# A change to a kernel

A Trainium2 kernel in raw Bass for eight cores. Each change is traced through the code before it is run; then its result is given, and at the end why.

## The inputs

From the reference program:

~~~python
kernel_name = 'mk_seq_preln_d1_jaxref_1024_ba9121'
def setup_inputs(seed: int = 0):
    np.random.seed(seed)
    _w = jnp.asarray
    def _L0_attn_setup():
        import jax, jax.numpy as jnp
        import numpy as np
        EPS = 1e-08
        def elu_feature_map(x):
            return jax.nn.elu(x) + 1.0
        key = jax.random.key(seed)
        ks = jax.random.split(key, 5)
        B, S, D = (2, 4096, 1024)
        scale = 1.0 / np.sqrt(D).astype(np.float32)
        x = jax.random.normal(ks[0], (B, S, D), dtype=jnp.float32)
        Wq = jax.random.normal(ks[1], (D, D), dtype=jnp.float32) * scale
        Wk = jax.random.normal(ks[2], (D, D), dtype=jnp.float32) * scale
        Wv = jax.random.normal(ks[3], (D, D), dtype=jnp.float32) * scale
        Wo = jax.random.normal(ks[4], (D, D), dtype=jnp.float32) * scale
        return {'x': x, 'Wq': Wq, 'Wk': Wk, 'Wv': Wv, 'Wo': Wo}
    _L0_attn_in = _L0_attn_setup()
    def _L0_ffn_setup():
        import jax, jax.numpy as jnp
        import numpy as np
        DIM, E, K, H = (1024, 8, 2, 4096)
        key = jax.random.key(seed)
        ks = jax.random.split(key, 5)
        s_in = 1.0 / np.sqrt(DIM)
        s_h = 1.0 / np.sqrt(H)
        return {'x': jax.random.normal(ks[0], (4, 2048, DIM), dtype=jnp.float32), 'Wr': jax.random.normal(ks[1], (DIM, E), dtype=jnp.float32) * s_in, 'W1': jax.random.normal(ks[2], (E, DIM, H), dtype=jnp.float32) * s_in, 'b1': jnp.zeros((E, H), dtype=jnp.float32), 'W2': jax.random.normal(ks[3], (E, H, DIM), dtype=jnp.float32) * s_h, 'b2': jnp.zeros((E, DIM), dtype=jnp.float32)}
    _L0_ffn_in = _L0_ffn_setup()
    _d = {
        "L0_attn_x": _L0_attn_in["x"],
        "L0_attn_Wq": _L0_attn_in["Wq"],
        "L0_attn_Wk": _L0_attn_in["Wk"],
        "L0_attn_Wv": _L0_attn_in["Wv"],
        "L0_attn_Wo": _L0_attn_in["Wo"],
        "L0_ffn_Wr": _L0_ffn_in["Wr"],
        "L0_ffn_W1": _L0_ffn_in["W1"],
        "L0_ffn_b1": _L0_ffn_in["b1"],
        "L0_ffn_W2": _L0_ffn_in["W2"],
        "L0_ffn_b2": _L0_ffn_in["b2"],
    }
    _x0 = _d["L0_attn_x"]
    _d["L0_attn_x"] = jax.random.normal(jax.random.fold_in(jax.random.key(seed), 1), (4, 4096, 1024), dtype=_x0.dtype)
    del _x0
    return _d
~~~

## The kernel

This version passes the check below. Parts that the changes do not touch are left out, as marked.

~~~python
import contextlib
import numpy as np
import concourse.bass as bass
import concourse.mybir as mybir
from concourse import bacc
from concourse.bass_utils import run_bass_kernel_spmd
F32 = mybir.dt.float32
BF16 = mybir.dt.bfloat16
U32 = mybir.dt.uint32
AF = mybir.ActivationFunctionType
ALU = mybir.AluOpType
AX = mybir.AxisListType
LN_EPS = 1e-5
ATTN_EPS = 1e-8
D, T, HID, E = 1024, 2048, 4096, 8
KC = D // 128
# ... lines 17 to 34 stand in the diff
    x_all = dram("x_all", [2 * NP, 128, D])
    wqkvo = dram("wqkvo", [4, KC, 128, D])
    w12 = dram("w12", [E * HC * 128, 2 * D])
    b12 = dram("b12", [E * 128, 64])
    wr_in = dram("wr_in", [128, KC, 8])
    cst_in = dram("cst_in", [128, C_ALL])
# ... lines 41 to 44 left out
    tab0 = dram("tab0", [BS, ROWW], U32)
    y = dram("y", [TR, D], F32, "ExternalOutput")
    tab = dram("tab", [TABR, ROWW], U32, "Internal")
    xn2 = dram("xn2", [TR, 2 * D], BF16, "Internal")
    es = contextlib.ExitStack()
    sbuf = lambda name, shape, dt=F32: es.enter_context(nc.sbuf_tensor(name, shape, dt))
    sem = lambda name: nc.alloc_semaphore(name=name)
    sems = lambda name, n: [nc.alloc_semaphore(name=f"{name}{i}") for i in range(n)]
    cst = sbuf("cst", [128, C_ALL])
    idf = sbuf("idf", [128, 128])
    idb = sbuf("idb", [128, 128], BF16)
    um = sbuf("um", [128, 128])
    slt = sbuf("slt", [128, 128], BF16)
    one = sbuf("one", [128, 128], BF16)
    wrhl = sbuf("wrhl", [128, KC, 16], BF16)
    bst = sbuf("bst", [128, 4, 6])
    mom = sbuf("mom", [128, 2, 12])
    lgt = sbuf("lgt", [128, 8, 8])
    rsc = sbuf("rsc", [128, 12])
    mbf = sbuf("mbf", [128, 8], BF16)
    base = sbuf("base", [128, 8])
    posu = sbuf("posu", [128, 2, 2], U32)
    trow = sbuf("trow", [128, 2, 2, ROWW], U32)
    den = sbuf("den", [128, 2, 8])
    gate = cst[:, C_GATE:C_GATE + 1]
    iop = cst[:, C_IOP:C_IOP + 1]
    aes = contextlib.ExitStack()
    asb = lambda name, shape, dt=F32: aes.enter_context(nc.sbuf_tensor(name, shape, dt))
    wkv = asb("wkv", [128, 2, 2, KC, D], BF16)
    wqo = asb("wqo", [128, 2, 2, KC, D], BF16)
    xr = asb("xr", [128, 3, D])
    xn = asb("xn", [128, D])
    xhl = asb("xhl", [128, 2, D], BF16)
    xT = asb("xT", [128, 2, KC, 128], BF16)
    qtm = asb("qtm", [128, D])
    ktm = asb("ktm", [128, D])
# ... lines 81 to 86 left out
    ahl = asb("ahl", [128, 2, D], BF16)
    aT = asb("aT", [128, 2, KC, 128], BF16)
    x2hl = asb("x2hl", [128, 2, D], BF16)
    x2T = asb("x2T", [128, 2, KC, 128], BF16)
    aes.close()
    att = qtm
    xTa = am[:, 0:8, :].rearrange("p h t -> p (h t)").bitcast(BF16).rearrange("p (a k t) -> p a k t", a=2, k=KC)
    zero = am[:, 8:16, :].rearrange("p h t -> p (h t)")
    wqo_f = wqo[:, :, :, :, :].rearrange("p a b k d -> p (a b k d)").bitcast(F32)
    wrf = x2T[:, 0, 0, :].bitcast(F32).rearrange("p (k e) -> p k e", k=KC)
    stq = [x2hl[:, :, :].rearrange("p a d -> p (a d)").bitcast(F32),
           x2T[:, :, :, :].rearrange("p a k t -> p (a k t)").bitcast(F32)]
# ... lines 99 to 122 stand in the diff
    d_const, v_setup, a_setup = sem("d_const"), sem("v_setup"), sem("a_setup")
    d_x = sems("d_x", 3)
    d_kv = sems("d_kv", 2 * KC)
    d_qo = sems("d_qo", 2)
    d_ys = sems("d_ys", 3)
    d_xn, d_zero, d_tab0 = sem("d_xn"), sem("d_zero"), sem("d_tab0")
    a_wh, v_wl = sem("a_wh"), sem("v_wl")
    v_var, a_sd, v_xn = sem("v_var"), sem("a_sd"), sem("v_xn")
    v_var2, a_sd2, v_xn2 = sem("v_var2"), sem("a_sd2"), sem("v_xn2")
    a_xh, v_xl, p_xt, a_xT, v_xT = (sem(n) for n in ("a_xh", "v_xl", "p_xt", "a_xT", "v_xT"))
    p_elu, a_exp, v_elu = sem("p_elu"), sem("a_exp"), sem("v_elu")
    p_v, a_v, v_ones = sem("p_v"), sem("a_v"), sem("v_ones")
    p_st, a_S = sem("p_st"), sem("a_S")
    p_qt, a_qT, v_qT = sem("p_qt"), sem("a_qT"), sem("v_qT")
    p_kt, a_kT, v_kT = sem("p_kt"), sem("a_kT"), sem("v_kT")
    p_sc, v_mk = sem("p_sc"), sem("v_mk")
    p_ou, v_ou = sem("p_ou"), sem("v_ou")
    a_ah, v_al, p_at, a_aT, v_aT = (sem(n) for n in ("a_ah", "v_al", "p_at", "a_aT", "v_aT"))
    p_wo, v_wo = sem("p_wo"), sem("v_wo")
    a_x2h, v_x2l, p_x2t, a_x2T, v_x2T = (sem(n) for n in ("a_x2h", "v_x2l", "p_x2t", "a_x2T", "v_x2T"))
    p_rl, v_rl, v_dif, a_e2, v_M = (sem(n) for n in ("p_rl", "v_rl", "v_dif", "a_e2", "v_M"))
    p_rk, v_rk, v_row = sem("p_rk"), sem("v_rk"), sem("v_row")
    d_sc = sems("d_sc", 2)
    v_chain, v_exp, v_map = sem("v_chain"), sem("v_exp"), sem("v_map")
    d_tb, d_bb, d_xg = sem("d_tb"), sem("d_bb"), sem("d_xg")
# ... lines 148 to 160 stand in the diff
            def proj(bank, xt, w, h, first=None):
                for k in range(KC):
                    if first is not None:
                        pe.wait_ge(a_wh, first + k + 1)
                        pe.wait_ge(v_wl, first + k + 1)
                    for a, b in ((0, 0), (0, 1), (1, 0)):
                        i = pe.matmul(pb[bank][:, :], xt[:, a, k, :], w[:, b, k, h * 512:(h + 1) * 512],
                                      start=(k == 0 and a + b == 0), stop=(k == KC - 1 and a == 1))
                return i
            def flips(bank, src):
                for k in range(KC):
                    i = pe.transpose(ph[bank][:, k * 128:(k + 1) * 128], src[:, k * 128:(k + 1) * 128], idb[:, :])
                return i
            def flips4(bank, src):
                for k in range(4):
                    i = pe.transpose(pb[bank][:, k * 128:(k + 1) * 128], src[:, k * 128:(k + 1) * 128], idf[:, :])
# ... lines 177 to 182 left out
            def state(i):
# ... lines 184 to 188 left out
                for hp in range(HP):
                    for r in range(2):
                        h = 2 * hp + r
                        m = pe.matmul(pb[hp // 4][64 * r:64 * r + 64, (hp % 4) * 65:(hp % 4) * 65 + 65],
                                      ktm[:, h * 64:(h + 1) * 64], vau[:, h, :],
                                      start=(i == 0 and hp % 4 == 0), stop=(i == 2 * NP - 1),
                                      skip_group_check=True)
# ... lines 196 to 224 left out
            def ranks():
                pe.matmul(pb[7][:, 0:8], slt[:, :], mbf[:, :], start=True, stop=True)
                pe.matmul(pb[7][:, 8:16], one[:, :], mbf[:, :], start=True, stop=True).then_inc(p_rk, 1)
# ... lines 228 to 247 left out
            for c in range(NP + 1):
                n0 = n_elu(c)
                live, prev, two = c < NP, c >= 1, c >= 2
# ... lines 251 to 344 left out
                if two:
                    pe.wait_ge(v_M, c - 1)
                    if not live:
# ... lines 348 to 355 left out
            pe.wait_ge(a_x2T, NP)
            pe.wait_ge(v_x2T, NP)
            pe.wait_ge(v_rl, NP - 1)
            logits()
            pe.wait_ge(v_M, NP)
# ... lines 361 to 373 stand in the diff
            pe.reg_mov(unit, 1)
# ... lines 375 to 457 stand in the diff
                act.activation(dst, src, AF.Copy).then_inc(a_wh, 1)
            def expo(bank, n):
                act.wait_ge(p_elu, n + 1)
                if n >= 2:
                    act.wait_ge(v_elu, n - 1)
                act.activation(et[:, n % 2, :], pb[bank][:, :], AF.Exp).then_inc(a_exp, 1)
            def v_evac(bank, n, scale):
                h = n % 2
                act.wait_ge(p_v, n + 1)
                act.activation(vau[:, 8 * h:8 * h + 8, 0:64], pb[bank][:, :].rearrange("p (h e) -> p h e", h=8),
                               AF.Copy, scale=scale).then_inc(a_v, 1)
# ... lines 469 to 471 left out
            def hi1(g):
# ... lines 473 to 475 left out
                act.activation(xhl[:, 0, :], xn[:, :], AF.Copy).then_inc(a_xh, 1)
            def xT_evac(g, bank):
# ... lines 478 to 480 left out
                act.activation(xTbuf(g)[:, 0], ph[bank].rearrange("p (k t) -> p k t", k=KC), AF.Copy).then_inc(a_xT, 1)
            def copy_state():
                for i in range(2):
                    for r in range(2):
                        rows = slice(64 * r, 64 * r + 64)
                        a = act.activation(sbd[rows, 4 * i:4 * i + 4, 65 * r:65 * r + 65],
                                           pb[i][rows, 0:260].rearrange("p (h e) -> p h e", h=4), AF.Copy)
                a.then_inc(a_S, 1)
            act.wait_ge(d_const, 96)
            act.activation(wrhl[:, :, 0:8], wrf[:, :, :], AF.Copy).then_inc(a_setup, 1)
# ... lines 491 to 512 left out
            for c in range(NP + 1):
                n0 = n_elu(c)
                live, prev, two = c < NP, c >= 1, c >= 2
# ... lines 516 to 521 left out
                if prev:
# ... lines 523 to 525 left out
                    act.activation(aT[:, 0], ph[6].rearrange("p (k t) -> p k t", k=KC), AF.Copy).then_inc(a_aT, 1)
                if live:
# ... lines 528 to 535 left out
                    act.activation(qT[:, 0:4, :], pb[6][:, :].rearrange("p (k t) -> p k t", k=4),
                                   AF.Copy).then_inc(a_qT, 1)
                    v_evac(2, 2 * NP + 2 * c, 1.0)
                    act.wait_ge(p_kt, 2 * c + 1)
                    act.activation(kT[:, 0:4, :], pb[6][:, :].rearrange("p (k t) -> p k t", k=4),
                                   AF.Copy).then_inc(a_kT, 1)
                if two:
# ... lines 543 to 545 left out
                    act.activation(x2T[:, 0], ph[4].rearrange("p (k t) -> p k t", k=KC), AF.Copy).then_inc(a_x2T, 1)
                if live:
# ... lines 548 to 553 left out
                if prev:
# ... lines 555 to 560 left out
                    act.activation(x2hl[:, 0, :], xn[:, :], AF.Copy).then_inc(a_x2h, 1)
                if live:
# ... lines 563 to 566 left out
                    act.activation(ahl[:, 0, :], att[:, :], AF.Copy).then_inc(a_ah, 1)
            act.wait_ge(p_x2t, 2 * NP - 1)
            act.activation(x2T[:, 0], ph[4].rearrange("p (k t) -> p k t", k=KC), AF.Copy).then_inc(a_x2T, 1)
            act.wait_ge(v_dif, NP)
            act.activation(rsc[:, 3:4], rsc[:, 2:3], AF.Exp).then_inc(a_e2, 1)
# ... lines 572 to 621 stand in the diff
            def landed(i):
                chain[0] += 1
                i.then_inc(v_chain, 1)
                dve.wait_ge(v_chain, chain[0])
            def norm(src, s, sv, sd, sx, n):
                m = lambda a: mom[:, s, a:a + 1]
                dve.bn_stats(bst[:, 2 * s, :], src[:, 0:512])
                landed(dve.bn_stats(bst[:, 2 * s + 1, :], src[:, 512:1024]))
# ... lines 630 to 634 left out
                for it in range(2):
                    landed(dve.tensor_scalar(m(5), m(col), m(2), m(col), ALU.mult, ALU.mult))
                    landed(dve.tensor_scalar(m(6), m(5), -0.5, 1.5, ALU.mult, ALU.add))
                    landed(dve.tensor_mul(m(7 + it), m(col), m(6)))
                    col = 7 + it
                dve.tensor_scalar(xn[:, :], src, m(0), m(col), ALU.subtract, ALU.mult).then_inc(sx, 1)
# ... lines 641 to 648 left out
            def xT_evac(g, bank):
# ... lines 650 to 652 left out
                dve.tensor_copy(xTbuf(g)[:, 1], ph[bank].rearrange("p (k t) -> p k t", k=KC)).then_inc(v_xT, 1)
            def split(dst_l, dst_h, src, n):
                dve.wait_ge(a_wh, n + 1)
                dve.tensor_sub(dst_l, src, dst_h).then_inc(v_wl, 1)
            def elu(bank, n, dst):
                dve.wait_ge(a_exp, n + 1)
                landed(dve.tensor_scalar_min(et[:, n % 2, :], et[:, n % 2, :], 1.0))
                dve.scalar_tensor_tensor(dst, pb[bank][:, :], 0.0, et[:, n % 2, :], ALU.max,
                                         ALU.add).then_inc(v_elu, 1)
            def x2_evac(c):
# ... lines 663 to 665 left out
                dve.tensor_copy(x2T[:, 1], ph[5].rearrange("p (k t) -> p k t", k=KC)).then_inc(v_x2T, 1)
# ... lines 667 to 696 left out
            def place(c):
# ... lines 698 to 701 left out
                landed(dve.tensor_add(L(4), base[:, :], pb[7][:, 0:8]))
                landed(dve.tensor_add(L(4), L(4), cst[:, C_OFF:C_OFF + 8]))
                landed(dve.tensor_add(base[:, :], base[:, :], pb[7][:, 8:16]))
# ... lines 705 to 707 left out
                dve.reduce_sum(R(8), L(5), axis=AX.X)
                landed(dve.reduce_sum(R(9), L(6), axis=AX.X))
# ... lines 710 to 715 left out
            dve.tensor_copy(idb[:, :], idf[:, :])
            dve.tensor_copy(vau[:, :, 64:65], gate.rearrange("p (a b) -> p a b", a=1).to_broadcast([128, NH, 1]))
# ... lines 718 to 723 left out
            for t in range(2 * KC):
                split(wkv[:, t // KC, 1, t % KC, :], wkv[:, t // KC, 0, t % KC, :], wqo_f[:, t * D:(t + 1) * D], t)
                if t == 3:
                    xT_evac(0, 7)
            for p in range(NP):
                norm1(p + 1)
                if p >= 1:
                    dve.wait_ge(p_st, p)
                elu(2, 2 * p, ktm[:, 0:512])
                lo1(p + 1)
# ... lines 734 to 740 stand in the diff
                live, prev, two = c < NP, c >= 1, c >= 2
                if live:
                    if prev:
                        dve.wait_ge(a_ah, c)
# ... lines 745 to 749 left out
                if prev:
# ... lines 751 to 753 left out
                    dve.tensor_copy(aT[:, 1], ph[7].rearrange("p (k t) -> p k t", k=KC)).then_inc(v_aT, 1)
                if live:
# ... lines 756 to 765 left out
                    dve.tensor_copy(qT[:, 4:8, :], pb[7][:, :].rearrange("p (k t) -> p k t", k=4)).then_inc(v_qT, 1)
                    dve.wait_ge(p_kt, 2 * c + 2)
                    dve.tensor_copy(kT[:, 4:8, :], pb[7][:, :].rearrange("p (k t) -> p k t", k=4)).then_inc(v_kT, 1)
# ... lines 769 to 771 left out
                def add_wo(h):
                    s = (NP + c - 1) % 3
                    cols = slice(h * 512, (h + 1) * 512)
                    dve.wait_ge(p_wo, 2 * (c - 1) + h + 1)
                    dve.tensor_add(xr[:, s, cols], xr[:, s, cols], pb[4 + h][:, :]).then_inc(v_wo, 1)
# ... lines 777 to 789 left out
                if live:
# ... lines 791 to 798 left out
                if live:
                    for i, hps in enumerate(((0, 1, 2), (3, 4, 5), (6, 7))):
                        n = 2 * len(hps)
                        o = pb[4 + i][:, 0:65 * n].rearrange("p (h e) -> p h e", h=n)
# ... lines 803 to 805 left out
                        dve.tensor_mul(att[:, hps[0] * 128:(hps[-1] + 1) * 128].rearrange("p (h e) -> p h e", h=n),
                                       o[:, :, 0:64],
                                       den[:, 1, 0:n].rearrange("p (h e) -> p h e", e=1).to_broadcast([128, n, 64])
# ... lines 809 to 814 left out
            top2(NP - 1)
            place(NP - 1)
            kk = lambda a, n: cst[:, a:a + n]
            row8 = lambda ap: ap.rearrange("p (e k) -> p e k", e=1).to_broadcast([128, 8, 8])
# ... lines 819 to 825 stand in the diff
                                      nbe[:, 7:8, 0:8].to_broadcast([128, NB, 8])))
                landed(dve.reduce_sum(B(dst), mpw[:, :, :], axis=AX.X))
                landed(dve.tensor_scalar_add(B(dst), B(dst), nbe[:, vec, 0:1]))
            dve.wait_ge(a_S, NP)
            for i in range(2):
                dve.memset(pb[i][:, :], 0.0)
# ... lines 832 to 834 left out
            landed(dve.tensor_tensor(mpe[:, :, :], col8(V(0)), row8(kk(C_K256, 8)), ALU.is_gt))
            landed(dve.reduce_sum(V(1), mpe[:, :, :], axis=AX.X))
            landed(dve.reduce_sum(nbe[:, 7, 0:1], V(1), axis=AX.X))
            landed(dve.tensor_scalar(nbe[:, 7, 1:2], nbe[:, 7, 0:1], -1.0, float(NB), ALU.mult, ALU.add))
# ... lines 839 to 841 left out
            landed(dve.scalar_tensor_tensor(V(4), kk(C_REV, 8), 2.0 ** -12, V(4), ALU.mult, ALU.add))
            landed(dve.tensor_tensor(mpe[:, :, :], row8(V(4)), col8(V(4)), ALU.is_gt))
            landed(dve.reduce_sum(V(5), mpe[:, :, :], axis=AX.X))
            landed(dve.scalar_tensor_tensor(V(1), V(5), nbe[:, 7, 1:2], V(1), ALU.is_lt, ALU.add))
# ... lines 846 to 851 left out
            landed(dve.tensor_mul(mpe[:, :, :], row8(V(1)), kk(C_LINC, 64).rearrange("p (e k) -> p e k", e=8)))
            landed(dve.reduce_sum(V(6), mpe[:, :, :], axis=AX.X))
            landed(dve.tensor_tensor(mp8[:, :, :], nbe[:, 6:7, 0:8].to_broadcast([128, NB, 8]),
                                     kk(C_BIO, NB).rearrange("p (b e) -> p b e", e=1).to_broadcast([128, NB, 8]),
                                     ALU.is_le))
            landed(dve.reduce_sum(B(0), mp8[:, :, :], axis=AX.X))
            landed(dve.tensor_mul(mpw[:, :, :], mp8[:, :, :], nbe[:, 1:2, 0:8].to_broadcast([128, NB, 8])))
            landed(dve.reduce_sum(B(1), mpw[:, :, :], axis=AX.X))
            landed(dve.tensor_scalar(B(4), B(0), float(HC * 128), iop, ALU.mult, ALU.add))
            landed(dve.tensor_tensor(wix[:, :, :], B(4).rearrange("p (b m) -> p b m", m=1).to_broadcast([128, NB, HC]),
                                     kk(C_M128, HC).rearrange("p (b m) -> p b m", b=1).to_broadcast([128, NB, HC]), ALU.add))
            landed(dve.tensor_scalar(bix[:, :], B(0), 128.0, iop, ALU.mult, ALU.add))
# ... lines 864 to 866 left out
            landed(dve.tensor_sub(B(1), kk(C_BIO, NB), B(1)))
            landed(dve.tensor_mul(B(1), B(1), B(2)))
            landed(dve.tensor_sub(B(3), B(3), B(1)))
            landed(dve.tensor_tensor(B(3), B(3), B(2), ALU.min))
            landed(dve.tensor_scalar_max(B(5), B(3), 1.0))
# ... lines 872 to 928 stand in the diff
            gp.wait_ge(d_tab0, 16)
            for c in range(NP):
                gp.wait_ge(v_row, c + 1)
                for s in range(2):
# ... lines 933 to 967 stand in the diff
            gp.wait_ge(v_map, 1)
            for par in range(2):
# ... lines 970 to 992 stand in the diff
                             (one[:, :], one_in), (wrf[:, :, :], wr_in)):
                sp.dma_start(out=dst, in_=src).then_inc(d_const, 16)
            def load_x(g):
                sp.dma_start(out=xr[:, g % 3, :], in_=x_all[g]).then_inc(d_x[g % 3], 16)
            load_x(0)
            for t in range(2 * KC):
                sp.dma_start(out=wqo_f[:, t * D:(t + 1) * D], in_=wqkvo[1 + t // KC, t % KC]).then_inc(d_kv[t], 16)
# ... lines 1000 to 1006 stand in the diff
                if p >= 2:
                    sp.wait_ge(a_wh, 2 * KC + p - 1)
                    sp.wait_ge(v_wl, 2 * KC + p - 1)
                sp.dma_start(out=stq[p % 2], in_=wqkvo[3 * (p // KC), p % KC]).then_inc(d_qo[p % 2], 16)
# ... lines 1011 to 1013 left out
            for c in range(NP + 1):
                if c >= 1:
# ... lines 1016 to 1020 left out
                    sp.dma_start(out=xn2[(c - 1) * 128:c * 128, :],
# ... lines 1022 to 1032 left out
def _stage_inputs(inputs, core):
    x = np.ascontiguousarray(np.asarray(inputs["L0_attn_x"], dtype=np.float32))
    b, half = core // 2, core % 2
    own = x[b, half * T:(half + 1) * T]
    pre = x[b, 0:T] if half == 1 else own
    cst = np.zeros((128, C_ALL), np.float32)
    cst[:, C_K256:C_K256 + 8] = np.arange(8) * float(BS)
    cst[:, C_LINC:C_LINC + 64] = np.tril(np.ones((8, 8))).reshape(-1)
    cst[:, C_BIO:C_BIO + NB] = np.arange(NB)
    cst[:, C_REV:C_REV + 8] = 8 - np.arange(8)
    cst[:, C_OFF:C_OFF + 8] = np.arange(8) * EROWS
    cst[:, C_TOK:C_TOK + NP] = np.arange(NP)[None, :] * 128 + np.arange(128)[:, None]
# ... lines 1045 to 1051 stand in the diff
    }
def _stage_weights(inputs):
    import ml_dtypes
# ... lines 1055 to 1062 stand in the diff
    tab0 = np.zeros((BS, ROWW), np.uint32)
# ... lines 1064 to 1070 stand in the diff
        "id_in": np.eye(128, dtype=np.float32),
        "slt_in": np.tril(np.ones((128, 128), np.float32), -1).T.astype(bfl),
        "one_in": np.ones((128, 128), bfl),
        "tab0": tab0,
    }
def kernel(**inputs):
# ... lines 1077 to 1079 left out
    for core in range(n_cores):
# ... lines 1081 to 1085 left out
    out = np.empty((4, 4096, D), np.float32)
    for core in range(n_cores):
        b, half = core // 2, core % 2
        out[b, half * T:(half + 1) * T] = np.asarray(res.results[core]["y"])[0:T]
    return out
~~~

## The check

Each version is built for the chip and then run in the instruction-level simulator with its race detector on. The run must end, and the outputs must be finite and agree with the reference within bounds. A version can fail by a data race, a semaphore race, a deadlock, NaN or inf, wrong values, a read of memory that it has not written, or a refusal by the build. The simulator fills memory that was never written with NaN and refuses most reads of bytes that still belong to an earlier tile. The race detector takes semaphore waits and drains, with what follows from them, as order. Queue order serves between TensorE's matmuls and transposes, except in the row-tile case below; on another engine it does not order a compute instruction's write after an earlier compute instruction's read, whatever the distance. It also counts as data races, when nothing orders them, two engines on one PSUM bank and 32-partition quadrant, reads included; two matmuls from different row tiles of one tiling mode into one bank and quadrant; and two Pool instructions in which different Q7 cores both read or both write the same 16 partitions, the cores being counted from each operand's start partition. A wait on an engine's compute instruction covers its earlier compute instructions. Most reads of SBUF or PSUM bytes last written under another tensor's name are refused, padding included.

## Change 1, to the kernel above

~~~diff
--- before.py
+++ after.py
@@ -17,18 +17,21 @@
 HC = HID // 128
 NH, HP = 16, 8
 NP = T // 128
-NB = T * 2 // 256 + E - 1
-BS = 256
+BS = 512
+NB = (T * 2 - E) // BS + E
+NG = BS // 128
+NU = 32
 EROWS = T
 TABR = E * EROWS + BS
 ROWW = 16
 TR = T + BS
-NQ = NB * HC
-NSTG, NSPL, NHB = 4, 5, 4
+NQ = NB * NU
+NSTG, NSPL = 5, 4
 C_K256, C_LINC, C_BIO, C_REV, C_OFF, C_TOK, C_IOP, C_GATE, C_M128, C_SLOT = (
     0, 8, 72, 72 + NB, 80 + NB, 88 + NB, 104 + NB, 105 + NB, 106 + NB, 106 + NB + HC)
-C_ALL = C_SLOT + 2
+C_ALL = C_SLOT + NG
 MAGIC = 12582912.0
+HBANK = (0, 1, 7)
 def build_program():
     nc = bacc.Bacc("TRN2", target_bir_lowering=False)
     dram = lambda name, shape, dt=F32, kind="ExternalInput": nc.dram_tensor(name, shape, dt, kind=kind).ap()
@@ -99,24 +102,24 @@
     stg = sbuf("stg", [128, NSTG, 2 * D])
     wh = sbuf("wh", [128, NSPL, 2 * D], BF16)
     wl = sbuf("wl", [128, NSPL, 2 * D], BF16)
-    xg = sbuf("xg", [128, 2, 2 * D], BF16)
-    xgT = sbuf("xgT", [128, 2, 2, KC, BS], BF16)
+    xg = sbuf("xg", [128, NG, 2 * D], BF16)
+    xgT = sbuf("xgT", [128, 2, KC, BS], BF16)
     hst = sbuf("hst", [128, 2, BS])
-    hh = sbuf("hh", [128, NHB, BS], BF16)
-    hl = sbuf("hl", [128, NHB, BS], BF16)
-    yT = sbuf("yT", [128, KC, BS])
-    ysb = sbuf("ysb", [128, 2, D])
-    tb = sbuf("tb", [128, 2, 2, ROWW], U32)
+    hh = sbuf("hh", [128, HC, BS], BF16)
+    hl = sbuf("hl", [128, HC, BS], BF16)
+    yT = sbuf("yT", [128, 2, BS])
+    ysb = sbuf("ysb", [128, NG, D])
+    tb = sbuf("tb", [128, 2, NG, ROWW], U32)
     bb = sbuf("bb", [128, 2, 64])
     mp8 = sbuf("mp8", [128, NB, 8])
     mpw = sbuf("mpw", [128, NB, 8])
     mpe = sbuf("mpe", [128, 8, 8])
     nbe = sbuf("nbe", [128, 8, 9])
     mpb = sbuf("mpb", [128, 8, NB])
-    mph = sbuf("mph", [128, 4, NB, 2])
+    mph = sbuf("mph", [128, 4, NB, NG])
     cnt = sbuf("cnt", [128, NB], U32)
-    tix = sbuf("tix", [128, NB, 2], U32)
-    wix = sbuf("wix", [128, NB, HC], U32)
+    tix = sbuf("tix", [128, NB, NG], U32)
+    wix = sbuf("wix", [128, NB, NU], U32)
     bix = sbuf("bix", [128, NB], U32)
     pb = [es.enter_context(nc.psum_tensor(f"pb{i}", [128, 512], F32)) for i in range(8)]
     ph = [p[:, :].bitcast(BF16) for p in pb]
@@ -148,13 +151,18 @@
     d_ws = sems("d_ws", NSTG)
     a_fh, v_fl = sem("a_fh"), sem("v_fl")
     p_xg, a_xg, v_xg = sem("p_xg"), sem("a_xg"), sem("v_xg")
-    p_h, a_g, v_h = sem("p_h"), sem("a_g"), sem("v_h")
-    p_w2, p_y, a_yT, v_yT = sem("p_w2"), sem("p_y"), sem("a_yT"), sem("v_yT")
-    p_yt, a_ys, v_ys = sem("p_yt"), sem("a_ys"), sem("v_ys")
+    p_h, a_g, a_hh, v_hl = sem("p_h"), sem("a_g"), sem("a_hh"), sem("v_hl")
+    p_u, a_yT, p_yt, v_ys = sem("p_u"), sem("a_yT"), sem("p_yt"), sem("v_ys")
     d_out = sem("d_out")
     def xTbuf(g):
         return xTa if g < NP and g % 2 else xT[:, :, :, :]
     n_elu = lambda c: 2 * NP + 4 * c
+    def unit_done(eng, q):
+        b, u = divmod(q, NU)
+        if u < NU // 2:
+            eng.wait_ge(p_h, b * HC + 2 * u + 2)
+        else:
+            eng.wait_ge(p_u, b * NU // 2 + u - NU // 2 + 1)
     with nc.Block() as block:
         @block.tensor
         def _(pe):
@@ -361,13 +369,13 @@
             pe.wait_ge(v_rk, NP - 1)
             ranks()
             def gather_flips(b, j):
-                n = 4 * b + j
-                half, part = divmod(j, 2)
+                n = 2 * NG * b + j
+                g, part = divmod(j, 2)
                 if n >= 2:
                     (pe.wait_ge(a_xg, n // 2) if part == 0 else pe.wait_ge(v_xg, n // 2))
                 for k in range(KC):
-                    i = pe.transpose(ph[6 + part][:, k * 128:(k + 1) * 128],
-                                     xg[:, half, part * D + k * 128:part * D + (k + 1) * 128], idb[:, :])
+                    i = pe.transpose(ph[4 + part][:, k * 128:(k + 1) * 128],
+                                     xg[:, g, part * D + k * 128:part * D + (k + 1) * 128], idb[:, :])
                 i.then_inc(p_xg, 1)
             unit, cols_n = pe.alloc_register("unit"), [pe.alloc_register(f"cols_n{i}") for i in range(2)]
             shp = [pe.shape_register(i) for i in range(2)]
@@ -375,83 +383,75 @@
             def extent(b):
                 pe.reg_load(cols_n[b % 2], cnt[0:1, b:b + 1])
                 pe.move_shape([shp[b % 2]], [[(unit, cols_n[b % 2]), (unit, unit), (unit, unit), (unit, unit)]])
-            def first(q):
-                b, m = divmod(q, HC)
-                if m == 0:
-                    extent(b)
-                live = shp[b % 2]
+            def split_ready(q):
                 pe.wait_ge(a_fh, q + 1)
                 pe.wait_ge(v_fl, q + 1)
-                if m == 0:
-                    pe.wait_ge(a_xg, 2 * b + 2)
-                    pe.wait_ge(v_xg, 2 * b + 2)
-                if q >= 2:
-                    pe.wait_ge(a_g, q - 1)
-                s = q % NSPL
+            def first(q, i):
+                b, u = divmod(q, NU)
+                n = b * HC + 2 * u + i
+                s, live = q % NSPL, shp[b % 2]
+                if n >= 3:
+                    pe.wait_ge(a_hh, n - 2)
                 for k in range(KC):
-                    cols = slice(k * 128, (k + 1) * 128)
+                    cols = slice(i * D + k * 128, i * D + (k + 1) * 128)
                     for w, a in ((wh, 0), (wh, 1), (wl, 0)):
-                        i = pe.matmul(pb[4 + q % 2][:, 0:BS].shape_from_register(live), w[:, s, cols],
-                                      xgT[:, b % 2, a, k, :].shape_from_register(live),
-                                      start=(k == 0 and w is wh and a == 0), stop=(k == KC - 1 and w is wl))
-                i.then_inc(p_h, 1)
+                        mm = pe.matmul(pb[HBANK[n % 3]][:, :].shape_from_register(live), w[:, s, cols],
+                                       xgT[:, a, k, :].shape_from_register(live),
+                                       start=(k == 0 and w is wh and a == 0), stop=(k == KC - 1 and w is wl))
+                return mm
             def second(q):
-                b, m = divmod(q, HC)
-                pe.wait_ge(v_h, q + 1)
-                if m == 0 and b:
-                    pe.wait_ge(a_yT, 4 * b)
-                    pe.wait_ge(v_yT, 4 * b)
-                s = q % NSPL
-                live = shp[b % 2]
-                for j in range(KC):
-                    cols = slice(D + j * 128, D + (j + 1) * 128)
+                b, u = divmod(q, NU)
+                j, half = divmod(u - NU // 2, 2)
+                n = KC * b + j
+                s, live = q % NSPL, shp[b % 2]
+                pe.wait_ge(a_hh, b * HC + 16 * half + 16)
+                pe.wait_ge(v_hl, b * HC + 16 * half + 16)
+                if half == 0 and n >= 2:
+                    pe.wait_ge(a_yT, n - 1)
+                for i in range(16):
+                    cols = slice(i * 128, (i + 1) * 128)
                     for w, src in ((wh, hh), (wh, hl), (wl, hh)):
-                        i = pe.matmul(pb[j // 2][:, (j % 2) * BS:(j % 2 + 1) * BS].shape_from_register(live), w[:, s, cols],
-                                      src[:, q % NHB, :].shape_from_register(live),
-                                      start=(m == 0 and j % 2 == 0 and w is wh and src is hh),
-                                      stop=(m == HC - 1 and w is wl), skip_group_check=True)
-                    if m == HC - 1 and j % 2 == 1 and j < KC - 1:
-                        i.then_inc(p_y, 1)
-                i.then_inc(p_w2, 1)
+                        mm = pe.matmul(pb[2 + j % 2][:, :].shape_from_register(live), w[:, s, cols],
+                                       src[:, 16 * half + i, :].shape_from_register(live),
+                                       start=(half == 0 and i == 0 and w is wh and src is hh),
+                                       stop=(half == 1 and i == 15 and w is wl))
+                mm.then_inc(p_u, 1)
             def y_flips(b, j):
-                n = 4 * b + j
-                half, part = divmod(j, 2)
-                pe.wait_ge(a_yT, 4 * b + 4)
-                pe.wait_ge(v_yT, 4 * b + 4)
-                if n >= 2:
-                    (pe.wait_ge(a_ys, n // 2) if part == 0 else pe.wait_ge(v_ys, n // 2))
-                for k in range(4):
-                    i = pe.transpose(pb[6 + part][:, k * 128:(k + 1) * 128],
-                                     yT[:, 4 * part + k, half * 128:(half + 1) * 128], idf[:, :])
+                n = KC * b + j
+                pe.wait_ge(a_yT, n + 1)
+                if n >= 1:
+                    pe.wait_ge(v_ys, n)
+                for g in range(NG):
+                    i = pe.transpose(pb[6][:, g * 128:(g + 1) * 128], yT[:, j % 2, g * 128:(g + 1) * 128], idf[:, :])
                 i.then_inc(p_yt, 1)
             pe.wait_ge(v_map, 1)
-            pe.wait_ge(d_xg, 32)
-            for j in range(4):
-                gather_flips(0, j)
+            for g in range(NG):
+                pe.wait_ge(d_xg, 16 * (g + 1))
+                gather_flips(0, 2 * g)
+                gather_flips(0, 2 * g + 1)
             for b in range(NB):
-                q = b * HC
-                for m in range(HC):
-                    first(q + m)
-                    if m == 0 and b:
-                        second(q - 1)
-                    if m >= 2:
-                        second(q + m - 2)
-                    if b and 4 <= m < 8:
-                        if m == 4 and b == 1:
-                            pe.wait_ge(a_xg, 2)
-                            pe.wait_ge(v_xg, 2)
-                        y_flips(b - 1, m - 4)
-                    if b + 1 < NB and 16 <= m < 20:
-                        if m == 16:
-                            pe.wait_ge(d_xg, 32 * (b + 2))
-                            if b:
-                                pe.wait_ge(a_ys, 2 * b)
-                                pe.wait_ge(v_ys, 2 * b)
-                        gather_flips(b + 1, m - 16)
-                second(q + HC - 2)
-            second(NQ - 1)
-            for j in range(4):
-                y_flips(NB - 1, j)
+                extent(b)
+                for u in range(NU):
+                    q = b * NU + u
+                    split_ready(q)
+                    if u < NU // 2:
+                        if u == 0:
+                            pe.wait_ge(a_xg, NG * (b + 1))
+                            pe.wait_ge(v_xg, NG * (b + 1))
+                        for i in range(2):
+                            mm = first(q, i)
+                            mm.then_inc(p_h, 1)
+                    else:
+                        second(q)
+                    if b and u == 1:
+                        y_flips(b - 1, KC - 1)
+                    if u >= 18 and u % 2 == 0:
+                        y_flips(b, (u - 18) // 2)
+                    if b + 1 < NB and 20 <= u < 20 + 2 * NG:
+                        if u % 2 == 0:
+                            pe.wait_ge(d_xg, 16 * (NG * (b + 1) + (u - 20) // 2 + 1))
+                        gather_flips(b + 1, u - 20)
+            y_flips(NB - 1, KC - 1)
         @block.scalar
         def _(act):
             def split(dst, src):
@@ -572,50 +572,50 @@
             def hi(q):
                 act.wait_ge(d_ws[q % NSTG], 16 * (q // NSTG + 1))
                 if q >= NSPL:
-                    act.wait_ge(p_w2, q - NSPL + 1)
+                    unit_done(act, q - NSPL)
                 act.activation(wh[:, q % NSPL, :], stg[:, q % NSTG, :], AF.Copy).then_inc(a_fh, 1)
-            def xg_evac(b, half):
-                act.wait_ge(p_xg, 4 * b + 2 * half + 1)
-                act.activation(xgT[:, b % 2, 0, :, half * 128:(half + 1) * 128],
-                               ph[6].rearrange("p (k t) -> p k t", k=KC), AF.Copy).then_inc(a_xg, 1)
-            def y_evac(b):
-                for j in range(4):
-                    if j == 0:
-                        act.wait_ge(p_y, 3 * b + 1)
-                    if j == 2:
-                        act.wait_ge(p_y, 3 * b + 2)
-                    act.activation(yT[:, j, :], pb[j // 2][:, (j % 2) * BS:(j % 2 + 1) * BS], AF.Identity,
-                                   bias=bb[:, b % 2, 32 + j:33 + j]).then_inc(a_yT, 1)
-            def ys(b, half):
-                act.wait_ge(p_yt, 4 * b + 2 * half + 1)
-                if b:
-                    act.wait_ge(d_out, 32 * b)
-                act.activation(ysb[:, half, 0:512], pb[6][:, :], AF.Copy,
-                               scale=tb[:, b % 2, half, 1:2].bitcast(F32)).then_inc(a_ys, 1)
+            def xg_evac(b, g):
+                act.wait_ge(p_xg, 2 * (NG * b + g) + 1)
+                act.activation(xgT[:, 0, :, g * 128:(g + 1) * 128],
+                               ph[4].rearrange("p (k t) -> p k t", k=KC), AF.Copy).then_inc(a_xg, 1)
+            def gelu(b, m):
+                n = b * HC + m
+                act.wait_ge(p_h, n + 1)
+                if n >= 2:
+                    act.wait_ge(v_hl, n - 1)
+                act.activation(hst[:, n % 2, :], pb[HBANK[n % 3]][:, :], AF.Gelu,
+                               bias=bb[:, b % 2, m:m + 1]).then_inc(a_g, 1)
+                if m == 0 and b:
+                    unit_done(act, b * NU - 1)
+                act.activation(hh[:, m, :], pb[HBANK[n % 3]][:, :], AF.Gelu,
+                               bias=bb[:, b % 2, m:m + 1]).then_inc(a_hh, 1)
+            def y_evac(b, j):
+                n = KC * b + j
+                unit_done(act, b * NU + 17 + 2 * j)
+                if n >= 2:
+                    act.wait_ge(p_yt, n - 1)
+                act.activation(yT[:, j % 2, :], pb[2 + j % 2][:, :], AF.Identity,
+                               bias=bb[:, b % 2, 32 + j:33 + j]).then_inc(a_yT, 1)
             hi(0)
             hi(1)
-            for half in range(2):
-                xg_evac(0, half)
+            for g in range(NG):
+                xg_evac(0, g)
             for q in range(NQ):
-                b, m = divmod(q, HC)
+                b, u = divmod(q, NU)
                 if q + 2 < NQ:
                     hi(q + 2)
-                if m == 0:
+                if u == 0:
                     act.wait_ge(d_bb, 16 * (b + 1))
-                act.wait_ge(p_h, q + 1)
-                if q >= 2:
-                    act.wait_ge(v_h, q - 1)
-                act.activation(hst[:, q % 2, :], pb[4 + q % 2][:, 0:BS], AF.Gelu,
-                               bias=bb[:, b % 2, m:m + 1]).then_inc(a_g, 1)
-                if b and m == 0:
-                    y_evac(b - 1)
-                if b and m in (5, 7):
-                    ys(b - 1, (m - 5) // 2)
-                if b + 1 < NB and m in (17, 19):
-                    xg_evac(b + 1, (m - 17) // 2)
-            y_evac(NB - 1)
-            ys(NB - 1, 0)
-            ys(NB - 1, 1)
+                    if b:
+                        y_evac(b - 1, KC - 1)
+                if u < NU // 2:
+                    gelu(b, 2 * u)
+                    gelu(b, 2 * u + 1)
+                if u >= 18 and u % 2 == 0:
+                    y_evac(b, (u - 18) // 2)
+                if b + 1 < NB and 21 <= u < 21 + 2 * NG and u % 2:
+                    xg_evac(b + 1, (u - 21) // 2)
+            y_evac(NB - 1, KC - 1)
         @block.vector
         def _(dve):
             chain = [0]
@@ -734,7 +734,7 @@
                 elu(3, 2 * p + 1, ktm[:, 512:1024])
                 split(wqo[:, p // KC, 1, p % KC, :], wqo[:, p // KC, 0, p % KC, :], stq[p % 2], 2 * KC + p)
                 if p == 0:
-                    dve.wait_ge(d_zero, 64)
+                    dve.wait_ge(d_zero, 32 * NG)
                 xT_evac(p + 1, 7)
             for c in range(NP + 1):
                 n0 = n_elu(c)
@@ -819,7 +819,7 @@
             col8 = lambda ap: ap.rearrange("p (e k) -> p e k", k=1).to_broadcast([128, 8, 8])
             V = lambda i: nbe[:, i, 0:8]
             B = lambda i: mpb[:, i, :]
-            halves = lambda ap: ap.rearrange("p (b h) -> p b h", h=1).to_broadcast([128, NB, 2])
+            groups = lambda ap: ap.rearrange("p (b h) -> p b h", h=1).to_broadcast([128, NB, NG])
             def per_block(dst, vec):
                 landed(dve.tensor_sub(V(7), nbe[:, vec, 1:9], nbe[:, vec, 0:8]))
                 landed(dve.tensor_mul(mpw[:, :, :], mp8[:, :, :],
@@ -872,57 +872,49 @@
             landed(dve.tensor_copy(cnt[:, :], B(5)))
             landed(dve.scalar_tensor_tensor(B(4), B(0), float(EROWS), B(1), ALU.mult, ALU.add))
             landed(dve.tensor_scalar_add(B(4), B(4), -float(E * EROWS)))
-            slot = kk(C_SLOT, 2).rearrange("p (b h) -> p b h", b=1).to_broadcast([128, NB, 2])
-            landed(dve.tensor_tensor(mph[:, 0, :, :], halves(B(3)), slot, ALU.is_gt))
-            landed(dve.tensor_mul(mph[:, 1, :, :], mph[:, 0, :, :], halves(B(4))))
+            slot = kk(C_SLOT, NG).rearrange("p (b h) -> p b h", b=1).to_broadcast([128, NB, NG])
+            landed(dve.tensor_tensor(mph[:, 0, :, :], groups(B(3)), slot, ALU.is_gt))
+            landed(dve.tensor_mul(mph[:, 1, :, :], mph[:, 0, :, :], groups(B(4))))
             landed(dve.tensor_add(mph[:, 2, :, :], mph[:, 1, :, :], slot))
             landed(dve.tensor_scalar_add(tix[:, :, :], mph[:, 2, :, :], float(E * EROWS)))
             dve.sem_inc(v_map, 1)
             def lo(q):
                 dve.wait_ge(a_fh, q + 1)
                 if q >= NSPL:
-                    dve.wait_ge(p_w2, q - NSPL + 1)
+                    unit_done(dve, q - NSPL)
                 dve.tensor_sub(wl[:, q % NSPL, :], stg[:, q % NSTG, :], wh[:, q % NSPL, :]).then_inc(v_fl, 1)
-            def xg_evac(b, half):
-                dve.wait_ge(p_xg, 4 * b + 2 * half + 2)
-                dve.tensor_copy(xgT[:, b % 2, 1, :, half * 128:(half + 1) * 128],
-                                ph[7].rearrange("p (k t) -> p k t", k=KC)).then_inc(v_xg, 1)
-            def y_evac(b):
-                for j in range(4, KC):
-                    if j == 4:
-                        dve.wait_ge(p_y, 3 * b + 3)
-                    if j == 6:
-                        dve.wait_ge(p_w2, HC * (b + 1))
-                    dve.tensor_scalar(yT[:, j, :], pb[j // 2][:, (j % 2) * BS:(j % 2 + 1) * BS],
-                                      bb[:, b % 2, 32 + j:33 + j], None, ALU.add).then_inc(v_yT, 1)
-            def ys(b, half):
-                dve.wait_ge(p_yt, 4 * b + 2 * half + 2)
-                if b:
-                    dve.wait_ge(d_out, 32 * b)
-                dve.tensor_scalar(ysb[:, half, 512:1024], pb[7][:, :], tb[:, b % 2, half, 1:2].bitcast(F32), None,
-                                  ALU.mult).then_inc(v_ys, 1)
+            def xg_evac(b, g):
+                dve.wait_ge(p_xg, 2 * (NG * b + g) + 2)
+                dve.tensor_copy(xgT[:, 1, :, g * 128:(g + 1) * 128],
+                                ph[5].rearrange("p (k t) -> p k t", k=KC)).then_inc(v_xg, 1)
+            def h_lo(b, m):
+                n = b * HC + m
+                dve.wait_ge(a_hh, n + 1)
+                dve.tensor_sub(hl[:, m, :], hst[:, n % 2, :], hh[:, m, :]).then_inc(v_hl, 1)
+            def ys(b, j):
+                dve.wait_ge(p_yt, KC * b + j + 1)
+                if b and j == 0:
+                    dve.wait_ge(d_out, 16 * NG * b)
+                dve.tensor_mul(ysb[:, :, j * 128:(j + 1) * 128], pb[6][:, :].rearrange("p (g d) -> p g d", g=NG),
+                               tb[:, b % 2, :, 1:2].bitcast(F32).to_broadcast([128, NG, 128])).then_inc(v_ys, 1)
             lo(0)
             lo(1)
-            for half in range(2):
-                xg_evac(0, half)
+            for g in range(NG):
+                xg_evac(0, g)
             for q in range(NQ):
-                b, m = divmod(q, HC)
+                b, u = divmod(q, NU)
                 if q + 2 < NQ:
                     lo(q + 2)
-                dve.wait_ge(a_g, q + 1)
-                if q >= NHB:
-                    dve.wait_ge(p_w2, q - NHB + 1)
-                landed(dve.tensor_copy(hh[:, q % NHB, :], hst[:, q % 2, :]))
-                dve.tensor_sub(hl[:, q % NHB, :], hst[:, q % 2, :], hh[:, q % NHB, :]).then_inc(v_h, 1)
-                if b and m == 0:
-                    y_evac(b - 1)
-                if b and m in (5, 7):
-                    ys(b - 1, (m - 5) // 2)
-                if b + 1 < NB and m in (17, 19):
-                    xg_evac(b + 1, (m - 17) // 2)
-            y_evac(NB - 1)
-            ys(NB - 1, 0)
-            ys(NB - 1, 1)
+                if u < NU // 2:
+                    h_lo(b, 2 * u)
+                    h_lo(b, 2 * u + 1)
+                if b and u == 2:
+                    ys(b - 1, KC - 1)
+                if u >= 19 and u % 2:
+                    ys(b, (u - 19) // 2)
+                if b + 1 < NB and 22 <= u < 22 + 2 * NG and u % 2 == 0:
+                    xg_evac(b + 1, (u - 22) // 2)
+            ys(NB - 1, KC - 1)
         @block.gpsimd
         def _(gp):
             gp.dma_start(out=tab[E * EROWS:TABR, :], in_=tab0).then_inc(d_tab0, 16)
@@ -933,35 +925,34 @@
                     gp.indirect_dma_start(tab, bass.IndirectOffsetOnAxis(ap=posu[:, c % 2, s:s + 1], axis=0),
                                           trow[:, c % 2, s, :], None).then_inc(d_sc[c % 2], 16)
             def table(b):
-                for half in range(2):
-                    gp.indirect_dma_start(tb[:, b % 2, half, :], None, tab,
-                                          bass.IndirectOffsetOnAxis(ap=tix[:, b, half:half + 1], axis=0)
+                for g in range(NG):
+                    gp.indirect_dma_start(tb[:, b % 2, g, :], None, tab,
+                                          bass.IndirectOffsetOnAxis(ap=tix[:, b, g:g + 1], axis=0)
                                           ).then_inc(d_tb, 16)
                 gp.indirect_dma_start(bb[:, b % 2, :], None, b12,
                                       bass.IndirectOffsetOnAxis(ap=bix[:, b:b + 1], axis=0)).then_inc(d_bb, 16)
             def tokens(b):
-                gp.wait_ge(d_tb, 32 * (b + 1))
+                gp.wait_ge(d_tb, 16 * NG * (b + 1))
                 if b:
-                    gp.wait_ge(p_xg, 4 * b)
-                for half in range(2):
-                    gp.indirect_dma_start(xg[:, half, :], None, xn2,
-                                          bass.IndirectOffsetOnAxis(ap=tb[:, b % 2, half, 0:1], axis=0)
+                    gp.wait_ge(p_xg, 2 * NG * b)
+                for g in range(NG):
+                    gp.indirect_dma_start(xg[:, g, :], None, xn2,
+                                          bass.IndirectOffsetOnAxis(ap=tb[:, b % 2, g, 0:1], axis=0)
                                           ).then_inc(d_xg, 16)
             def weights(q):
                 if q >= NSTG:
                     gp.wait_ge(a_fh, q - NSTG + 1)
                     gp.wait_ge(v_fl, q - NSTG + 1)
                 gp.indirect_dma_start(stg[:, q % NSTG, :], None, w12,
-                                      bass.IndirectOffsetOnAxis(ap=wix[:, q // HC, q % HC:q % HC + 1], axis=0)
+                                      bass.IndirectOffsetOnAxis(ap=wix[:, q // NU, q % NU:q % NU + 1], axis=0)
                                       ).then_inc(d_ws[q % NSTG], 16)
             def results(b):
-                gp.wait_ge(a_ys, 2 * b + 2)
-                gp.wait_ge(v_ys, 2 * b + 2)
+                gp.wait_ge(v_ys, KC * (b + 1))
                 if b:
-                    gp.wait_ge(d_out, 32 * b)
-                for half in range(2):
-                    gp.indirect_dma_start(y, bass.IndirectOffsetOnAxis(ap=tb[:, b % 2, half, 0:1], axis=0),
-                                          ysb[:, half, :], None, compute_op=ALU.add).then_inc(d_out, 16)
+                    gp.wait_ge(d_out, 16 * NG * b)
+                for g in range(NG):
+                    gp.indirect_dma_start(y, bass.IndirectOffsetOnAxis(ap=tb[:, b % 2, g, 0:1], axis=0),
+                                          ysb[:, g, :], None, compute_op=ALU.add).then_inc(d_out, 16)
             gp.wait_ge(v_exp, 1)
             for q in range(NSTG):
                 weights(q)
@@ -970,23 +961,23 @@
                 gp.wait_ge(d_sc[par], 16 * NP)
             table(0)
             gp.wait_ge(d_xn, 16 * NP)
-            gp.wait_ge(d_zero, 64)
+            gp.wait_ge(d_zero, 32 * NG)
             tokens(0)
             for s in range(3):
                 gp.wait_ge(d_ys[s], 16 * len(range((s - NP) % 3, NP, 3)))
             for q in range(NSTG, NQ):
-                b, m = divmod(q, HC)
+                b, u = divmod(q, NU)
                 weights(q)
-                if b and m == 12:
+                if b and u == 8:
                     results(b - 1)
-                if b + 1 < NB and m == 14:
+                if b + 1 < NB and u == 10:
                     if b:
-                        gp.wait_ge(d_out, 32 * b)
+                        gp.wait_ge(d_out, 16 * NG * b)
                     table(b + 1)
-                if b + 1 < NB and m == 16:
+                if b + 1 < NB and u == 12:
                     tokens(b + 1)
             results(NB - 1)
-            gp.wait_ge(d_out, 32 * NB)
+            gp.wait_ge(d_out, 16 * NG * NB)
         @block.sync
         def _(sp):
             for dst, src in ((cst[:, :], cst_in), (idf[:, :], id_in), (um[:, :], um_in), (slt[:, :], slt_in),
@@ -1000,7 +991,7 @@
                 if t in (7, 11):
                     load_x((t - 3) // 4)
             sp.wait_ge(v_setup, 1)
-            for i in range(2):
+            for i in range(NG):
                 sp.dma_start(out=xn2[T + 128 * i:T + 128 * (i + 1), :], in_=zero.bitcast(BF16)).then_inc(d_zero, 16)
                 sp.dma_start(out=y[T + 128 * i:T + 128 * (i + 1), :], in_=zero).then_inc(d_zero, 16)
             for p in range(NP):
@@ -1045,7 +1036,7 @@
     cst[:, C_IOP] = np.arange(128)
     cst[:, C_GATE] = half
     cst[:, C_M128:C_M128 + HC] = np.arange(HC) * 128
-    cst[:, C_SLOT:C_SLOT + 2] = np.arange(128)[:, None] + np.array([0, 128])
+    cst[:, C_SLOT:C_SLOT + NG] = np.arange(128)[:, None] + 128 * np.arange(NG)
     return {
         "x_all": np.ascontiguousarray(np.concatenate([pre, own]).reshape(2 * NP, 128, D)),
         "cst_in": cst,
@@ -1055,8 +1046,8 @@
     bfl = np.dtype(ml_dtypes.bfloat16)
     f32 = lambda n: np.asarray(inputs[n], dtype=np.float32)
     wqkvo = np.stack([f32(f"L0_attn_W{n}").T.reshape(KC, 128, D) for n in "qkvo"])
-    W1 = f32("L0_ffn_W1").reshape(E, KC, 128, HC, 128).transpose(0, 3, 2, 1, 4).reshape(E, HC, 128, D)
-    W2 = f32("L0_ffn_W2").reshape(E, HC, 128, D)
+    W1 = f32("L0_ffn_W1").reshape(E, KC, 128, 16, 2, 128).transpose(0, 3, 2, 4, 1, 5).reshape(E, 16, 128, 2 * D)
+    W2 = f32("L0_ffn_W2").reshape(E, 2, 16, 128, KC, 128).transpose(0, 4, 1, 3, 2, 5).reshape(E, 16, 128, 2 * D)
     b12 = np.zeros((E, 128, 64), np.float32)
     b12[:, :, 0:HC] = f32("L0_ffn_b1").reshape(E, HC, 128).transpose(0, 2, 1)
     b12[:, :, 32:32 + KC] = f32("L0_ffn_b2").reshape(E, KC, 128).transpose(0, 2, 1)
@@ -1064,7 +1055,7 @@
     tab0[:, 0] = T + np.arange(BS)
     return {
         "wqkvo": np.ascontiguousarray(wqkvo),
-        "w12": np.concatenate([W1, W2], axis=3).reshape(E * HC * 128, 2 * D),
+        "w12": np.concatenate([W1, W2], axis=1).reshape(E * NU * 128, 2 * D),
         "b12": b12.reshape(E * 128, 64),
         "wr_in": np.ascontiguousarray(f32("L0_ffn_Wr").reshape(KC, 128, 8).transpose(1, 0, 2)),
         "um_in": np.triu(np.ones((128, 128), np.float32)),
~~~

### Trace

1. Hunks in order.
 - Constants: BS 256 to 512, NB = 4088//512 + 8 = 15, NG 4, NU 32, NSTG 5, NSPL 4, HBANK (0, 1, 7).
 - SBUF: xg, hst, hh, hl, yT, ysb, tb, mph, tix and wix are resized and xgT is reshaped, so every later FFN buffer moves.
 - Semaphores: p_w2, p_y, v_h, v_yT and a_ys go; a_hh, v_hl and p_u come; unit_done is new.
 - PE: first on banks 0, 1, 7; second on 2, 3; gather flips on 4, 5; y flips on 6.
 - ACT: two Gelu passes (hst, hh), and y_evac per j.
 - DVE: h_lo, ys through bank 6, d_zero at 32*NG, groups.
 - Pool: four gathers and scatters per block. SP: eight zero fills. Host: W1 and W2 repacked.

2. Block map. Do 15 blocks suffice? The sum of ceil(c/512) over 8 experts with 4096 entries is at most 15 and at least 8, so there are at most 7 spares; `ALU.is_lt` adds at most one per expert. C_M128 has 32 entries, which matches NU. Some lines of this calculation are left out. The count itself closes.

3. Weights. W1's transpose gives (E, 16, p, 2, KC, 128), so column i*D + k*128 is hidden tile 2u+i: matches `first`. W2 gives (E, KC, 2, p, 16, 128), so unit 16+2j+half has column i*128: matches `divmod(u - NU // 2, 2)`. Row (e*32+u)*128+p matches wix. Values agree.

4. PE and ACT in the H phase. n=0,1,2 use banks 0, 1, 7; n=3 waits a_hh 1, which follows both Gelu reads of bank 0. hst[n%2] is rewritten at n=2 after v_hl 1. hh of block 1 at m=0 waits unit_done(31) = p_u 16, the last second of block 0. hl follows a_hh in h_lo, and is covered through it. Ordered.

5. Y phase. Could it deadlock? At u=20 second (j=2) waits a_yT 1; ACT's y_evac(0,0) at u=18 waits p_u 2, from unit 17. y_flips(0,0) at u=18 waits a_yT 1, and DVE's ys at u=19 waits p_yt 1. The tail j=7 runs at u=0 (ACT), 1 (PE), 2 (DVE) of the next block. For the last block the trailing calls do it. Pool's results at u=8 waits v_ys 8b, reachable by then. unit_done(q-4) always names an older unit. No cycle.

6. xgT is now single. Block 1's evacuation waits for p_xg after flips at u=20, behind every first of block 0 on PE, whose matmuls complete in order by the Trainium skill's TensorE page. xg is refilled after p_xg 8b. tb and bb of b+1 reuse the b-1 slots after d_out 64b and v_ys 8b. Closed. d_zero: 8 DMAs times 16 = 128 = 32*NG. Closed.

7. Space, bytes per partition from stg: stg 40960, wh to 57344, wl to 73728, xg to 90112, xgT to 106496, hst to 110592, hh to 143360, hl to 176128, yT to 180224, ysb to 196608, tb to 197120, bb to 197632, mp8 198112, mpw 198592, mpe 198848, nbe 199136, mpb 199616, mph 200576, cnt about 200640, tix about 200880, wix about 202800, bix about 202860. Persistent buffers add about 3556: 206.4 thousand, under about 208 KiB. It fits.

8. These bytes alias attention buffers, since `aes.close()` comes before stg. Attention offsets: wkv 0–65536, wqo –131072, xr –143360, xn –147456, xhl –151552, xT –155648, qtm –159744, ktm –163840. The omitted declarations can be sized from their uses: et 4096 and am 8192 (xTa needs eight F32 tiles for 2048 bf16), vau 4160 (16x65), sbd 4160 (8x130), qT and kT 4096 each; 28800 in all if they are F32. Then ahl 192640–196736, aT –200832, x2hl –204928, x2T –209024. With the persistent part that is about 212580, just inside the limit, which supports the sizes.

9. Is hh safe over xr, which the y stores read? hh[m] reaches 131072 at m=20, unit 10. Pool issues weights 5 and later only after the d_ys waits, so unit 10 depends on them. Closed. mp8 to mph lie in aT; its last readers are the Wo matmuls, and DVE's add_wo waited p_wo 2*NP, so the map arithmetic follows. Closed.

10. wix and bix: about 200880–202860, inside x2hl (200832–204928). Who last reads x2hl? PE's flips, and `sp.dma_start(out=xn2[(c - 1) * 128:c * 128, :], ...)`, storing the 2*D bf16 row whose two halves x2hl holds. The final one, c=NP, signals d_xn 16*NP. DVE writes wix with `dve.tensor_tensor(wix[:, :, :], ...)` before v_map. The PE side is ordered through the logits. Is the DMA? Printed DVE waits on the way are a_S, p_wo and the routing chain; none is d_xn. Pool's `gp.wait_ge(d_xn, 16 * NP)` comes after v_map, later than the write and on another engine. Reuse of x2hl by later chunks can only demand earlier stores, never the last.

11. In the old layout was this overlap present? stg 32768, wh and wl 20480 each, xg 8192, xgT 16384, hst, hh, hl 2048 each, yT 8192, ysb 8192 and tb 256 put mp8 near 121 thousand, and wix (23*32*4 = 2944) ends below 131072: all in wqo, read by PE only. So the old order needed no DVE wait for the store. The diff adds none. The source expression of the store and a few DVE lines are left out; no printed wait supplies the edge.

12. Does time help? The store is issued after x2hl's halves are written, while routing and the map chain run; that gap is not an order. The Trainium skill's DMA page says the completion semaphore is the ordering available to an author. The race detector would report DVE's write of wix against the DMA read of x2hl, on any schedule without that edge.

13. Operands: `tensor_mul` of bank 6 with an SBUF broadcast has one PSUM input; `shape_from_register` on 512 columns is one bank; each y transpose fills 128 columns. These are legal.

14. Weighing: the block arithmetic, packing, banks and semaphores of the new loop close. What remains is the moved wix and bix, with the end of tix, over x2hl, unordered against the last xn2 store. The forecast is a data race, with residual doubt from the omitted declarations and waits.

Verdict before the run: it fails with a data race (chance of passing: 24 in 100).

### Result

The version failed with a data race.

~~~text
RaceCondition: Single-core race (core 0)
WRITE(wix) without proper synchronization with prior op READ(x2hl) that updates d_xn to 256, but this WRITE only waited on d_xn >= 240. The prior op is SDMA packets on HWDGE queue of SP (qSPDynamicHW) engines 0,1,2,3,4,5,6,7,8,9,10,11,12,13,14,15 (#109 on engine 0).
Prior Instruction I-49890 :  SP DMACopy wait:S[v_x2l]>=16 out=[dt.bfloat16@xn2_set+3932160:[[2048, 128], [1, 2048]]] in=[dt.bfloat16@x2hl_set:[[2048, 128], [1, 2048]]] queue=qSPDynamicHW mode=Copy oob_is_err=True cce_op=AluOpType.bypass single_packet=False ant_dge_precooked=True  update:S[d_xn]+=16
Current Instruction I-43672 : DVE TensorTensor wait:S[v_chain]>=939 out=[dt.uint32@wix_set:[[480, 128], [1, 480]]] in=[dt.float32@mpb_set+60:[[120, 128], [1, 15], [0, 32]], dt.float32@cst_set+121:[[157, 128], [0, 15], [1, 32]]] op=AluOpType.add  update:S[v_chain]++1
~~~

## Trying a fix

Step 10 found it: I-43672 writes `wix` knowing 240 of `d_xn`; the last `x2hl` store brings 256, `16 * NP`. DVE must wait before that write. Separately, PE's partial `d_xg` waits may count sibling gathers' increments; each block needs its full 64.

~~~diff
--- before.py
+++ after.py
@@ -426,6 +426,6 @@
                 i.then_inc(p_yt, 1)
             pe.wait_ge(v_map, 1)
+            pe.wait_ge(d_xg, 16 * NG)
             for g in range(NG):
-                pe.wait_ge(d_xg, 16 * (g + 1))
                 gather_flips(0, 2 * g)
                 gather_flips(0, 2 * g + 1)
@@ -449,6 +449,6 @@
                         y_flips(b, (u - 18) // 2)
                     if b + 1 < NB and 20 <= u < 20 + 2 * NG:
-                        if u % 2 == 0:
-                            pe.wait_ge(d_xg, 16 * (NG * (b + 1) + (u - 20) // 2 + 1))
+                        if u == 20:
+                            pe.wait_ge(d_xg, 16 * NG * (b + 2))
                         gather_flips(b + 1, u - 20)
             y_flips(NB - 1, KC - 1)
@@ -859,4 +859,5 @@
             landed(dve.reduce_sum(B(1), mpw[:, :, :], axis=AX.X))
             landed(dve.tensor_scalar(B(4), B(0), float(HC * 128), iop, ALU.mult, ALU.add))
+            dve.wait_ge(d_xn, 16 * NP)
             landed(dve.tensor_tensor(wix[:, :, :], B(4).rearrange("p (b m) -> p b m", m=1).to_broadcast([128, NB, HC]),
                                      kk(C_M128, HC).rearrange("p (b m) -> p b m", b=1).to_broadcast([128, NB, HC]), ALU.add))
~~~

The DVE wait stands before `wix`, `bix`, `cnt` and `tix` are written, and the last store depends on nothing DVE does later. Pool issues all four gathers at u == 12 before PE's wait at u == 20, so neither wait should deadlock. Counts of 256 and 64 per block match the increments. No space is added. The remaining risk is another moved buffer over a reader in a left-out line, or a bound on the results. Chance of passing: 82 in 100.

The patched version passed the check.

The run confirms that the three waits together clear the check; it was not run on a chip. The `d_xn` wait cures the reported fault. The full `d_xg` waits close a race that no run showed, and no run tested that hunk alone; they give up starting a group's flips before its sibling gathers land. "all four gathers at u == 12" is false for block 0: `tokens(0)` precedes the loop. That the last store needs nothing later from DVE rests on left-out SP lines.

## Why change 1 failed

The rule comes from the message: an engine's write must be ordered after an earlier DMA's reads of the same bytes. The order is normally a wait, directly or through others, for the DMA's full completion count; queueing the DMA earlier, or a partial count, does not give it.

In the passing kernel the address protected the write: `wix` ended at about 128300, inside `wqo`, so no DVE wait for the store was needed.

The printed code gives no other order between the store's read and DVE's write, so on a chip `xn2` rows could be corrupted; no run shows how likely that is.

The trace in hindsight. Step 10 decided it, with the pair, the missing `d_xn` edge and the remark that reuse covers every store but the last. Steps 7 and 8 gave the addresses, step 8 from guessed sizes of left-out declarations; the message confirms the overlap of `wix` with `x2hl`.

Step 11, "read by PE only", is false: DVE's `split` also reads `wqo` as `dst_h`; only the late readers are PE.

Step 14, "semaphores of the new loop close", is false: `tokens` puts four gathers in flight on one `d_xg`, and PE waits `16 * (g + 1)`, partial counts that other gathers' engine increments can fill, as the DMA skill page warns. No run shows that race: the first run reported only `wix`, and the patched version already waits for the full count. The old wait took both gathers' full 32.

To carry over. When resized buffers share space with closed ones, recompute which old buffer each moved table now covers, and check that its first writer is ordered, directly or through other engines, after every earlier access to those bytes, a DMA's access normally by its full count. Where a wait is split into parts of one DMA semaphore's total, check whether another transfer in flight can fill the part.
